# A change to a kernel

A Trainium2 kernel in raw Bass. Each change is traced through the code before it is run; then its result is given, and at the end why.

## The inputs

From the reference program:

~~~python
kernel_name = 'mk_gps_d1_gnn_r8_3b8bc5'
~~~

The reference program's inputs, by name, type and shape:

~~~text
x: float32 [1250, 512]
src: int32 [20000]
dst: int32 [20000]
edge_type_2: int32 [20000]
L0_gnn_basis1: float32 [30, 512, 512]
L0_gnn_att1: float32 [2, 30]
L0_gnn_gate_w1: float32 [2, 512, 1]
L0_gnn_root1: float32 [512, 512]
L0_gnn_bias1: float32 [512]
L0_gnn_basis2: float32 [30, 512, 512]
L0_gnn_att2: float32 [2, 30]
L0_gnn_gate_w2: float32 [2, 512, 1]
L0_gnn_root2: float32 [512, 512]
L0_gnn_bias2: float32 [512]
L0_mix_ln1_g: float32 [2, 512]
L0_mix_ln1_b: float32 [2, 512]
L0_mix_ln2_g: float32 [2, 512]
L0_mix_ln2_b: float32 [2, 512]
L0_mix_Wq: float32 [2, 512, 512]
L0_mix_bq: float32 [2, 512]
L0_mix_Wk: float32 [2, 512, 512]
L0_mix_bk: float32 [2, 512]
L0_mix_Wv: float32 [2, 512, 512]
L0_mix_bv: float32 [2, 512]
L0_mix_Wo: float32 [2, 512, 512]
L0_mix_bo: float32 [2, 512]
L0_mix_proj: float32 [2, 256, 64]
L0_mix_W1: float32 [2, 512, 2048]
L0_mix_b1: float32 [2, 2048]
L0_mix_W2: float32 [2, 2048, 512]
L0_mix_b2: float32 [2, 512]
L0_ffn_Wq: float32 [512, 1024]
L0_ffn_bq: float32 [1024]
L0_ffn_keys: float32 [8, 2, 256, 64]
L0_ffn_w_down: float32 [65536, 512]
L0_ffn_w_up: float32 [65536, 512]
~~~

## The kernel

This version passes the check below. Parts that the changes do not touch are left out, as marked.

~~~python
from contextlib import ExitStack
import concourse.bass as bass
from concourse import mybir
F32 = mybir.dt.float32
I32 = mybir.dt.int32
U32 = mybir.dt.uint32
ALU = mybir.AluOpType
ACT = mybir.ActivationFunctionType
AX = mybir.AxisListType.X
ds = bass.ds
NODES, DIM, EDGES = 1250, 512, 20000
P = 125
TILES = NODES // P
PAIRS = TILES // 2
# ... lines 15 to 27 left out
PKH, NKEYS, TOPK, HALF = 8, 256, 8, 64
SLOTS = PKH * TOPK
RING = 16
# ... lines 31 to 34 left out
def build(nc, a, out):
    with ExitStack() as ctx:
# ... lines 37 to 45 left out
        res_d = dram("res_d", [NODES, DIM])
        adj_zero = adj[0:CELLS, :].rearrange("(z p f w) o -> z p f (w o)", z=5, p=P, f=4)
        adj_2d = adj[0:CELLS, :].rearrange("(k r) o -> k (r o)", r=NODES)
        def tok(ap):
            return ap.rearrange("(t p) d -> p t d", p=P)
        h = sb("h", [P, TILES, DIM])
        ident = sb("ident", [128, 128])
        ones = sb("ones", [HEADS, P])
        zeros = sb("zeros", [128, 128])
# ... lines 55 to 61 left out
        qv = sb("qv", [128, 10200])
# ... lines 63 to 65 left out
        st6 = sb("st6", [P, TILES, 6])
        mv = sb("mv", [P, TILES, 2])
        rs = sb("rs", [P, 4, TILES])
        small = sb("small", [P, 408])
        psum = [ctx.enter_context(nc.psum_tensor(f"bank{i}", [128, 512], F32)) for i in range(8)]
        def view(region, at, shape, parts=128):
            n = 1
            for s in shape:
                n *= s
            v = region[0:parts, at:at + n]
            if len(shape) == 2:
                v = v.rearrange("p (a b) -> p a b", a=shape[0])
            if len(shape) == 3:
                v = v.rearrange("p (a b c) -> p a b c", a=shape[0], b=shape[1])
            return v
# ... lines 81 to 86 left out
        zst = view(stage, 0, [2, DIM], P)
# ... lines 88 to 111 left out
        wrel = qv[:, 0:8192].rearrange("p (l r k) -> p l r k", l=2, r=2)
        zrel = view(big, 0, [COLT, DIM], P)
        xroot = view(big, 10240, [TILES, DIM], P)
        x1 = view(big, 15360, [TILES, DIM], P)
# ... lines 116 to 118 left out
        gx = view(stage, 0, [2, DIM], P)
        gx_t = view(stage, 1024, [2, 4 * P])
        gate = small[:, 400:404].rearrange("p (j r) -> p j r", j=2)
        keybd = wflat[:, 4096:8192].rearrange("p (h n) -> p h n", h=PKH)
        wqf = wflat[:, 0:4096].rearrange("p (k n) -> p k n", k=KC)
        diags = view(stage, 2024, [DRING, P], P)
        res_p = view(stage, 3024, [2, DIM], P)
# ... lines 126 to 133 stand in the diff
        top_v = view(qv, 3072, [PKH, 2, TOPK], P)
        top_i = qv[0:P, 3200:3328].bitcast(U32).rearrange("p (h s k) -> p h s k", h=PKH, s=2)
        top_f = view(qv, 3328, [PKH, 2, TOPK], P)
        sums = view(qv, 3456, [PKH, TOPK * TOPK], P)
        best_v = view(qv, 3968, [PKH, TOPK], P)
        best_i = qv[0:P, 4032:4096].bitcast(U32).rearrange("p (h k) -> p h k", h=PKH)
        best_hi = qv[0:P, 4096:4160].bitcast(U32)
        best_lo = qv[0:P, 4160:4224].bitcast(U32)
        hi_f = view(qv, 4224, [PKH * TOPK], P)
        lo_f = view(qv, 4288, [PKH * TOPK], P)
        pick = view(qv, 4352, [PKH, TOPK, TOPK], P)
        pick_a = view(qv, 4864, [SLOTS], P)
        pick_b = view(qv, 4928, [SLOTS], P)
        slot_f = view(qv, 4992, [SLOTS], P)
        slots = qv[0:P, 5056:5120].bitcast(I32)
# ... lines 149 to 189 left out
        def hold_dve():
            holds[0] = (holds[0] + 1) % 12
            nc.vector.memset(tick[:, holds[0]:holds[0] + 1], 0.0)
# ... lines 193 to 195 left out
        def rsqrt(dve, s, n, src, c0, w, row=0):
            v, y, t = (rs[:, k, c0:c0 + w] for k in (1, row, 2))
            yi, vi = y.bitcast(I32), v.bitcast(I32)
            nc.vector.tensor_scalar(v, src, EPS_LN, None, ALU.add).then_inc(s, 1)
            dve.wait_ge(s, n + 1)
            nc.vector.tensor_scalar(yi, vi, -0.5, MAGIC, ALU.mult, ALU.add).then_inc(s, 1)
            n += 2
            for _ in range(4):
                dve.wait_ge(s, n)
                nc.vector.tensor_tensor(t, y, y, ALU.mult).then_inc(s, 1)
                dve.wait_ge(s, n + 1)
                nc.vector.tensor_tensor(t, t, v, ALU.mult).then_inc(s, 1)
                dve.wait_ge(s, n + 2)
                nc.vector.tensor_scalar(t, t, -0.5, 1.5, ALU.mult, ALU.add).then_inc(s, 1)
                dve.wait_ge(s, n + 3)
                nc.vector.tensor_tensor(y, y, t, ALU.mult).then_inc(s, 1)
                n += 4
            return n
        RSQ = 18
        LN0_DONE = 3 * TILES + RSQ
        def setup_pool():
            nc.gpsimd.memset(ident[:, :], 0.0).then_inc(s_const, 1)
            nc.gpsimd.memset(ones[:, :], 1.0).then_inc(s_const, 1)
            nc.gpsimd.memset(zeros[:, :], 0.0).then_inc(s_const, 1)
# ... lines 220 to 248 left out
        def setup_sp(sp):
            sp.dma_start(h[:, :, :], tok(a["x"])).then_inc(s_xin, 16)
# ... lines 251 to 261 left out
            sp.dma_start(tok(xn_d), h[:, :, :]).then_inc(s_xnw, 16)
            sp.wait_ge(s_const, 7)
            for n in range(5):
                sp.dma_start(adj_zero[n], zbuf.unsqueeze(1).to_broadcast([P, 4, CELLS // (20 * P)])).then_inc(s_adjz, 16)
            sp.wait_ge(s_adjz, 5 * 16)
            wo_load_sp(sp, 0)
        def setup_dve(dve):
# ... lines 269 to 271 left out
            nc.vector.tensor_scalar(e_f[:, 2, :], e_f[:, 2, :], 0.0, float(NODES), ALU.not_equal, ALU.mult).then_inc(s_cell, 1)
# ... lines 273 to 275 left out
            nc.vector.scalar_tensor_tensor(cell, e_f[:, 2, :], float(NODES), e_f[:, 0, :], ALU.mult, ALU.add).then_inc(s_cell, 1)
# ... lines 277 to 280 left out
            for t in range(TILES):
                nc.vector.bn_stats(st6[:, t, :], h[:, t, :]).then_inc(s_ln, 1)
            dve.wait_ge(s_ln, TILES)
            for t in range(TILES):
                nc.vector.bn_aggr(mv[:, t, :], st6[:, t, :]).then_inc(s_ln, 1)
            dve.wait_ge(s_ln, 2 * TILES)
            rsqrt(dve, s_ln, 2 * TILES, mv[:, :, 1], 0, TILES)
            dve.wait_ge(s_ln, 2 * TILES + RSQ)
            for t in range(TILES):
                nc.vector.tensor_scalar(h[:, t, :], h[:, t, :], mv[:, t, 0:1], rs[:, 0, t:t + 1], ALU.subtract, ALU.mult).then_inc(s_ln, 1)
        def merge_dve(dve, i):
            dve.wait_ge(s_cellb, 16)
            for n in range(CHUNK):
                part = big[0:P, ds(i * 4096 + P * n, P)]
                nc.vector.scalar_tensor_tensor(part, part, cell[:, ds(i * CHUNK + n, 1)], wmask,
                                               ALU.is_equal, ALU.mult, accum_out=code[:, ds(i * CHUNK + n, 1)]).then_inc(s_code, 1)
        def edge_index_dve(dve):
# ... lines 298 to 302 left out
            nc.vector.tensor_tensor(trash, trash, cell, ALU.subtract).then_inc(s_idx, 1)
            dve.wait_ge(s_idx, 2)
            nc.vector.tensor_tensor(trash, trash, flag, ALU.mult).then_inc(s_idx, 1)
            dve.wait_ge(s_idx, 3)
            nc.vector.tensor_tensor(e_idx[:, :], trash, cell, ALU.add).then_inc(s_idx, 1)
        def setup_pe(pe):
            pe.wait_ge(s_const, CONSTS)
            pe.wait_ge(s_cell, 4)
            nc.tensor.transpose(psum[0][:, 0:P], cell[:, 0:128], ident[0:P, 0:P])
            nc.tensor.transpose(psum[0][0:GROUPS - 128, 128:128 + P], cell[:, 128:GROUPS], ident[0:P, 0:P]).then_inc(s_cellp, 1)
        ADDS = dict(w=13 * 16, pj=32, pjT=1, pjS=4, stat=1 + 2 * TILES + RSQ, z=TILES, yT_pe=KC * PAIRS, yT=KC * PAIRS, q_pe=KC * PAIRS,
# ... lines 314 to 320 stand in the diff
        s_comb0 = sem("relation_sums_zeroed")
        s_basis = [sem(f"basis_ring_{n}") for n in range(4)]
        proj_st = ctx_flat[:, 0:256].rearrange("p (k d) -> p k d", k=2)
        W_LOADS = 12 * 16
        BLOCKS = 2 * BASES // PAIRS
        BRING = 4
        def sq1(ap):
            return ap.rearrange("p a b -> p (a b)")
# ... lines 329 to 341 left out
        def mlp_loads_sp(sp, l):
            sp.wait_ge(m["ctx"], l * ADDS["ctx"] + 4)
            sp.dma_start(w1_sb, a["L0_mix_W1"][l].rearrange("(k p) n -> p k n", p=128)).then_inc(m["mw"], 16)
            sp.dma_start(w2_sb, a["L0_mix_W2"][l].rearrange("(k p) n -> p k n", p=128)).then_inc(m["mw"], 16)
            sp.dma_start(b_2, a["L0_mix_b2"][l].partition_broadcast(P)).then_inc(m["mw"], 16)
        def bases_sp(sp, l=0):
            sp.wait_ge(m["hat"], 2 + 2 * TILES)
            sp.sem_inc(s_comb, 2 * BRING)
            with sp.Fori(0, PAIRS) as i:
                for n in range(BLOCKS):
                    gl, b = n // (BLOCKS // 2), n % (BLOCKS // 2)
# ... lines 353 to 356 left out
        def attn1_dve(dve, l):
            dve.wait_ge(m["pjT"], l * ADDS["pjT"] + 1)
            for s in range(2):
                rows = slice(64 * s, 64 * s + 64)
                nc.vector.memset(projbd[rows, FEATS * (1 - s):FEATS * (2 - s)], 0.0).then_inc(m["pjS"], 1)
                nc.vector.tensor_scalar(projbd[rows, FEATS * s:FEATS * s + FEATS], psum[7][rows, 0:FEATS], NORM, None,
                                        ALU.mult).then_inc(m["pjS"], 1)
            if l == 1:
                dve.wait_ge(g_sem[1]["z"], 4 + 2 * TILES)
                dve.wait_ge(g_sem[1]["st"], 16 + 16 * PAIRS)
# ... lines 367 to 371 left out
            for t in range(TILES):
                nc.vector.bn_stats(st6[:, t, :], h[:, t, :]).then_inc(m["stat"], 1)
            dve.wait_ge(m["stat"], l * ADDS["stat"] + 1 + TILES)
            for t in range(TILES):
                nc.vector.bn_aggr(mv[:, t, :], st6[:, t, :]).then_inc(m["stat"], 1)
# ... lines 377 to 382 left out
            with dve.Fori(0, PAIRS) as i:
                dve.wait_ge(m["yT_pe"], l * ADDS["yT_pe"] + i * KC + KC)
                for j in range(2):
                    nc.vector.tensor_scalar(zst[:, j, :], sq1(h[:, ds(i * 2 + j, 1), :]), mv[:, ds(i * 2 + j, 1), 0:1].rearrange("p a b -> p (a b)"),
                                            rs[:, 0, ds(i * 2 + j, 1)], ALU.subtract, ALU.mult).then_inc(m["z"], 1)
# ... lines 388 to 398 left out
                nc.vector.tensor_scalar(diag[:, ds(i * 2, 2), :, :].rearrange("p t s h -> p (t s h)"), psum[0][0:P, 0:32],
                                        0.5 * NORM * NORM, None, ALU.mult).then_inc(m["dg"], 1)
# ... lines 401 to 410 left out
            nc.vector.tensor_scalar(kmax_d, ident[0:HEADS, 0:HEADS], kmax_t, None, ALU.mult).then_inc(m["gmx"], 1)
# ... lines 412 to 415 left out
            nc.vector.tensor_tensor(kneg, diag[:, :, 1, :], kmax_all.unsqueeze(1).to_broadcast([P, TILES, HEADS]), ALU.add).then_inc(m["gmx"], 1)
# ... lines 417 to 483 left out
        def attn1_act(act, l):
            act.wait_ge(m["w"], l * ADDS["w"] + W_LOADS)
            with act.Fori(0, PAIRS) as i:
# ... lines 487 to 497 left out
                for n in range(8):
                    j, c = n // 4, n % 4
                    act.wait_ge(m["kmx"], l * ADDS["kmx"] + i * 8 + n + 1)
                    nc.scalar.activation(sq1(kdash[:, ds(i * 2 + j, 1), 512 * c:512 * c + 512]), psum[6 + n % 2][0:P, :],
                                         ACT.Copy).then_inc(m["kd"], 1)
# ... lines 503 to 537 left out
        def attn3_dve(dve, l):
            dve.wait_ge(m["ctx_pe"], l * ADDS["ctx_pe"] + 2 + TILES)
            with dve.Fori(0, PAIRS) as i:
                nc.vector.tensor_copy(q_st, q_t[:, :, ds(i * PT, PT)]).then_inc(m["qs"], 1)
                def normalize(j):
                    dve.wait_ge(m["o_pe"], l * ADDS["o_pe"] + i * 2 + j + 1)
                    for b in range(2):
                        nc.vector.reciprocal(rden[:, j, 4 * b:4 * b + 4].unsqueeze(2),
                                             psum[4 + b][0:P, 0:4 * (HD + 1)].rearrange("p (h d) -> p h d", h=4)[:, :, HD:HD + 1]).then_inc(m["rd"], 1)
                    dve.wait_ge(m["rd"], l * ADDS["rd"] + i * 4 + 2 * j + 2)
                    for b in range(2):
                        nc.vector.tensor_tensor(o_sb[:, j, 256 * b:256 * b + 256].rearrange("p (h d) -> p h d", h=4),
                                                psum[4 + b][0:P, 0:4 * (HD + 1)].rearrange("p (h d) -> p h d", h=4)[:, :, 0:HD],
                                                rden[:, j, 4 * b:4 * b + 4].unsqueeze(2).to_broadcast([P, 4, HD]), ALU.mult).then_inc(m["o"], 1)
                def residual(j):
                    ht = sq1(h[:, ds(i * 2 + j, 1), :])
                    dve.wait_ge(m["at_pe"], l * ADDS["at_pe"] + i * 2 + j + 1)
                    nc.vector.tensor_tensor(ht, psum[7][0:P, :], ht, ALU.add).then_inc(m["hat"], 1)
                    dve.wait_ge(m["hat"], l * ADDS["hat"] + i * 4 + 2 * j + 3)
                    nc.vector.tensor_tensor(ht, ht, b_o, ALU.add).then_inc(m["hat"], 1)
                for n in range(STEPS + 1):
                    if n < STEPS:
# ... lines 560 to 563 left out
                        nc.vector.scalar_tensor_tensor(qneg[:, n % 2, :], qmax[:, n % 2, :], -1.0,
                                                       diag[:, ds(i * 2 + j, 1), 0, 2 * c:2 * c + 2].rearrange("p o s -> p (o s)"),
                                                       ALU.mult, ALU.subtract).then_inc(m["qn"], 1)
# ... lines 567 to 574 left out
        def attn3_act(act, l):
            if l == 0:
                act.sem_inc(m["qT_pe"], 2)
            with act.Fori(0, PAIRS) as i:
                def turn(j):
                    act.wait_ge(m["oT_pe"], l * ADDS["oT_pe"] + i * 2 + j + 1)
                    nc.scalar.activation(o_t[:, j, :], psum[6][:, 0:4 * P], ACT.Copy).then_inc(m["oT"], 1)
                for n in range(STEPS):
                    act.wait_ge(m["qn"], l * ADDS["qn"] + i * STEPS + n + 1)
                    act.wait_ge(m["qT_pe"], l * ADDS["qT_pe"] + i * STEPS + n + 1)
                    for s in range(2):
                        op = nc.scalar.activation(qfeat[:, n % 2, FEATS * s:FEATS * s + FEATS], psum[n % 2][0:P, FEATS * s:FEATS * s + FEATS],
                                                  ACT.Exp, bias=qneg[:, n % 2, s:s + 1])
# ... lines 588 to 593 stand in the diff
            if l == 0:
                pe.sem_inc(m["qx"], 2)
            if l == 0:
# ... lines 597 to 599 left out
            if l == 0:
                pe.sem_inc(m["oT"], 1)
            if l == 0:
                pe.sem_inc(m["hat"], 2)
            with pe.Fori(0, PAIRS) as i:
                pe.wait_ge(m["qs"], l * ADDS["qs"] + i + 1)
                def out_proj(j):
                    pe.wait_ge(m["o"], l * ADDS["o"] + i * 4 + 2 * j + 4)
                    pe.wait_ge(m["oT"], l * ADDS["oT"] + i * 2 + j + 1)
                    for k in range(KC):
                        mm = nc.tensor.transpose(psum[6][:, P * k:P * k + P], o_sb[:, j, 128 * k:128 * k + 128], ident[0:P, 0:P])
                    mm.then_inc(m["oT_pe"], 1)
                def out_mm(j):
                    pe.wait_ge(m["oT"], l * ADDS["oT"] + i * 2 + j + 2)
                    pe.wait_ge(m["hat"], l * ADDS["hat"] + i * 4 + 2 * j + 1)
# ... lines 615 to 617 left out
                    mm.then_inc(m["at_pe"], 1)
                for n in range(STEPS + 2):
# ... lines 620 to 629 left out
                    if n >= 2:
# ... lines 631 to 634 left out
                        for s in range(2):
                            hh = 2 * c + s
                            for q in range(2):
                                mm = nc.tensor.matmul(psum[4 + hh // 4][0:P, (HD + 1) * (hh % 4):(HD + 1) * (hh % 4 + 1)],
                                                      qfeat_t[:, n % 2, P * (2 * s + q):P * (2 * s + q) + P], ctx_sb[:, 2 * hh + q, :],
                                                      start=(q == 0), stop=(q == 1), skip_group_check=True)
                        if c == KC - 1:
                            mm.then_inc(m["o_pe"], 1)
                out_proj(0)
# ... lines 644 to 655 stand in the diff
                ht = sq1(h[:, ds(i * 2 + j, 1), :])
                dve.wait_ge(m["f2_pe"], l * ADDS["f2_pe"] + i * 2 + j + 1)
                nc.vector.tensor_tensor(ht, psum[5 + j][0:P, :], ht, ALU.add).then_inc(m["hf"], 1)
# ... lines 659 to 682 stand in the diff
                    dve.wait_ge(s_comb, i * (2 * BLOCKS) + 2 * n + 2 * BRING)
# ... lines 684 to 698 stand in the diff
                for n in range(HH * half, HH * half + HH):
                    pe.wait_ge(m["f1"], l * ADDS["f1"] + i * HC + n + 1)
                    for k in range(KC):
# ... lines 702 to 707 stand in the diff
                            pe.wait_ge(m["f1"], l * ADDS["f1"] + i * HC + k + 5)
                        mm = nc.tensor.matmul(psum[5 + j][0:P, :], act_t[:, k % HH, P * j:P * j + P], w2_sb[:, k, :],
                                              start=(k == 0), stop=(k == HC - 1))
                    if half == 1:
                        mm.then_inc(m["f2_pe"], 1)
        def mlp_start_pe(pe, l):
            pe.wait_ge(m["mw"], l * ADDS["mw"] + 48)
            pe.wait_ge(m["hat"], l * ADDS["hat"] + 2 + 2 * TILES)
        def mlp_pe(pe):
# ... lines 717 to 735 stand in the diff
        OUT_DONE = 4 + 2 * TILES
        COMB_DONE = 2 * BRING + 2 * 2 * BASES
        b_g = b_v
        xin = view(stage, 2024, [2, DIM], P)
        def gcn_sp(sp, gl):
            g = g_sem[gl]
            if gl == 0:
# ... lines 743 to 749 left out
            sp.dma_start(root_sb, a[f"L0_gnn_root{gl + 1}"].rearrange("(k p) n -> p k n", p=128)).then_inc(g["w"], 16)
            for r in range(RELS):
                sp.dma_start(c_gate[:, :, r], a[f"L0_gnn_gate_w{gl + 1}"][r].rearrange("(k p) o -> p (k o)", p=128), allow_slow_non_contiguous=True).then_inc(g["w"], 16)
            sp.dma_start(b_g, a[f"L0_gnn_bias{gl + 1}"].partition_broadcast(P)).then_inc(g["w"], 16)
            if gl == 0:
                with sp.Fori(0, PAIRS) as i:
                    sp.wait_ge(g["xT_pe"], i * 2 + 2)
                    sp.dma_start(gx, tok(xn_d)[:, ds(i * 2, 2), :]).then_inc(g["x"], 16)
            sp.sem_inc(g["agg"], 2)
            with sp.Fori(0, PAIRS) as i:
# ... lines 760 to 773 stand in the diff
            pe.wait_ge(m["hf"], 2 + 2 * TILES)
            pe.sem_inc(g["z"], 4)
            pe.sem_inc(g["r"], 2)
            with pe.Fori(0, PAIRS) as i:
                pe.wait_ge(g["x"], (i + 1) * (16 if gl == 0 else 1))
                for j in range(2):
                    pe.wait_ge(g["gt"], i * 2 + j + 1)
                    for k in range(KC):
                        mm = nc.tensor.transpose(psum[j][:, P * k:P * k + P], gx[:, j, 128 * k:128 * k + 128], ident[0:P, 0:P])
# ... lines 783 to 801 left out
            with pe.Fori(0, PAIRS) as i:
                for j in range(2):
                    pe.wait_ge(s_slab[gl][j], i * 16 + 16)
# ... lines 805 to 808 left out
        def gcn_act(act, gl):
            g = g_sem[gl]
            act.sem_inc(g["gt"], 2)
            act.sem_inc(g["xT_pe"], 2)
            with act.Fori(0, PAIRS) as i:
                for j in range(2):
                    act.wait_ge(g["xT_pe"], i * 2 + j + 3)
                    nc.scalar.activation(gx_t[:, j, :], psum[j][:, 0:4 * P], ACT.Copy).then_inc(g["xT"], 1)
                for j in range(2):
# ... lines 818 to 820 left out
                    for r in range(RELS):
                        act.wait_ge(g["z_pe"], i * 6 + 3 * j + r + 1)
                        nc.scalar.activation(sq1(zrel[:, ds(i * 2 + (j + r * TILES), 1), :]), psum[2 + 3 * j + r][0:P, :], ACT.Identity,
                                             scale=gate[:, j, r:r + 1]).then_inc(g["z"], 1)
        def gcn_dve(dve, gl):
            g = g_sem[gl]
            dve.wait_ge(g["w"], 64)
            dve.sem_inc(g["st"], 16)
            if gl == 1:
                dve.wait_ge(g_sem[0]["out"], OUT_DONE)
            with dve.Fori(0, PAIRS) as i:
                if gl == 1:
                    dve.wait_ge(g["xT_pe"], i * 2 + 2)
                    nc.vector.tensor_copy(gx, x1[:, ds(i * 2, 2), :]).then_inc(g["x"], 1)
                for j in range(2):
                    dve.wait_ge(g["z_pe"], i * 6 + 3 * j + 3)
                    nc.vector.tensor_tensor(sq1(xroot[:, ds(i * 2 + j, 1), :]), psum[4 + 3 * j][0:P, :], b_g, ALU.add).then_inc(g["r"], 1)
            with dve.Fori(0, PAIRS) as i:
                if gl == 1:
                    dve.wait_ge(g["st"], i * 16 + 16)
                for j in range(2):
# ... lines 842 to 844 left out
                    nc.vector.tensor_tensor(dst, psum[j][0:P, :], sq1(xroot[:, ds(t, 1), :]), ALU.add).then_inc(g["out"], 1)
# ... lines 846 to 851 left out
        p_w, p_keys, p_keysT, p_keysS, p_res, p_h, p_ln, p_x, p_xT_pe, p_xT, p_q_pe, p_q, p_s_pe, p_top, p_exp, p_slots, p_vals, p_dn, p_up, p_diag, p_out = (
            sem("mem_" + n) for n in ("weights keys keysT_pe keys_placed residual_in h ln x xT_pe xT q_pe q s_pe top exp slots vals dots_done "
                                      "rows_added weights_placed taken").split())
        s_row = [sem(f"mem_row_{n}") for n in range(RING)]
# ... lines 856 to 860 left out
        QB = 4
        EXP_AT = 48
# ... lines 863 to 866 left out
        def mem_sp(sp):
            sp.wait_ge(m["gmx"], ADDS["gmx"] + 5)
            for half in range(2):
                for hh in range(PKH):
                    sp.dma_start(keys_st[:, 2 * hh:2 * hh + 2, HALF * half:HALF * half + HALF],
                                 a["L0_ffn_keys"][hh, half].rearrange("(n p) d -> p n d", p=128)).then_inc(p_keys, 16)
            sp.dma_start(wqf, a["L0_ffn_Wq"].rearrange("(k p) n -> p k n", p=128)).then_inc(p_w, 16)
            sp.dma_start(c_bqf, a["L0_ffn_bq"].rearrange("(h p) -> p h", p=128), allow_slow_non_contiguous=True).then_inc(p_w, 16)
            sp.wait_ge(m["hat"], ADDS["hat"] + 2 + 2 * TILES)
            sp.wait_ge(g_sem[1]["st"], 16 + 16 * PAIRS)
            sp.dma_start(res_p, tok(res_d)[:, 0:2, :]).then_inc(p_res, 16)
            def store(i, j):
                sp.wait_ge(p_out, i * 2 + (j + 2))
                sp.dma_start(tok(out)[:, ds(i * 2 + j, 1), :], acc_of[j].unsqueeze(1)).then_inc(s_out[j], 16)
            with sp.Fori(0, PAIRS - 1) as i:
                sp.wait_ge(p_h, i * 2 + 2)
                sp.dma_start(res_p, tok(res_d)[:, ds(i * 2 + 2, 2), :]).then_inc(p_res, 16)
# ... lines 884 to 889 left out
        def mem_pool(pool):
            pool.wait_ge(m["hat"], ADDS["hat"] + 2 + 2 * TILES)
            for s in range(2):
                nc.gpsimd.memset(keybd[64 * s:64 * s + 64, :, NKEYS * (1 - s):NKEYS * (2 - s)], 0.0).then_inc(p_keysS, 1)
            pool.sem_inc(p_up, RING)
            pool.sem_inc(s_hold, 1)
            pool.sem_inc(p_diag, 1)
            def tile(i, j):
                if j == 0:
                    pool.wait_ge(s_hold, i * (4 * SLOTS // HOLD) + 1)
                pool.wait_ge(p_slots, i * 2 + (j + 1))
                for n in range(2 * SLOTS):
                    s = n % SLOTS
                    if s % HOLD == 0:
                        if (s < RING) == (n < SLOTS):
                            pool.wait_ge(p_up, i * (2 * SLOTS) + (j * SLOTS + s + HOLD))
                        elif n < SLOTS:
                            pool.wait_ge(p_dn, i * (2 * SLOTS) + (j * SLOTS + s - RING + HOLD))
                        else:
                            pool.wait_ge(p_dn, i * (2 * SLOTS) + (j * SLOTS + SLOTS - RING + s + HOLD))
                        hold_pool().then_inc(s_hold, 1)
                    nc.gpsimd.indirect_dma_start(
                        out=ring[n % RING], out_offset=None, in_=a["L0_ffn_w_down" if n < SLOTS else "L0_ffn_w_up"],
                        in_offset=bass.IndirectOffsetOnAxis(ap=slots_of[j][:, s:s + 1], axis=0)).then_inc(s_row[n % RING], 16)
            with pool.Fori(0, PAIRS) as i:
                tile(i, 0)
                tile(i, 1)
        def mem_pe(pe):
            pe.wait_ge(p_keys, 16 * 2 * PKH)
            pe.wait_ge(m["hat"], ADDS["hat"] + 2 + 2 * TILES)
            for u in range(2 * PKH):
                mm = nc.tensor.transpose(psum[2 + u // 4][:, 128 * (u % 4):128 * (u % 4) + 128], keys_st[:, u, :], ident[:, :])
# ... lines 922 to 928 stand in the diff
            def scores(t, j, hh):
                pe.wait_ge(p_q, t * PKH + (j * PKH + hh + 1))
                pe.wait_ge(p_top, t * TOPN + (j * TOPN + 4 * max(hh - 1, 0) + 16))
                nc.tensor.matmul(psum[3 + hh % 2][0:P, :], pq_t[:, hh, :], keybd[:, hh, :], start=True, stop=True).then_inc(p_s_pe, 1)
            def queries(b):
                for hh in range(QB * b, QB * b + QB):
                    for k in range(KC):
                        mm = nc.tensor.matmul(psum[1 + b][:, P * (hh % QB):P * (hh % QB) + P], wqf[:, k, 128 * hh:128 * hh + 128],
                                              xl_t[:, P * k:P * k + P], start=(k == 0), stop=(k == KC - 1), skip_group_check=True)
                mm.then_inc(p_q_pe, 1)
# ... lines 939 to 947 stand in the diff
                for s in range(first, first + n):
                    pe.wait_ge(p_diag, t * SLOTS + (j * SLOTS + s + 2))
                    pe.wait_ge(s_row[s % RING], landed(t, j, SLOTS + s))
# ... lines 951 to 974 stand in the diff
            act.wait_ge(p_keysT, 1)
            act.wait_ge(p_w, 32)
            for s in range(2):
                for b in range(4):
# ... lines 979 to 991 stand in the diff
                act.wait_ge(p_exp, t * 2 + (2 * j + 1))
                nc.scalar.activation(probs.rearrange("p h k -> p (h k)"), probs.rearrange("p h k -> p (h k)"), ACT.Exp).then_inc(p_exp, 1)
            def place(t, j, first, n):
                if first == 0:
                    act.wait_ge(p_vals, t + (j + 1))
                for s in range(first, first + n):
# ... lines 998 to 1019 stand in the diff
            n = 16
            def step(ins, sync=True):
                nonlocal n
                ins.then_inc(p_top, 1)
                n += 1
                if sync:
                    dve.wait_ge(p_top, t * TOPN + n)
                    hold_dve()
            for hh in range(PKH):
                dve.wait_ge(p_s_pe, t * PKH + (hh + 1))
                hold_dve()
                for s in range(2):
                    step(nc.vector.max(top_v[:, hh, s, :], psum[3 + hh % 2][0:P, NKEYS * s:NKEYS * s + NKEYS]), sync=(s == 1))
                for s in range(2):
                    step(nc.vector.max_index(top_i[:, hh, s, :], top_v[:, hh, s, :], psum[3 + hh % 2][0:P, NKEYS * s:NKEYS * s + NKEYS]), sync=False)
            dve.wait_ge(p_top, t * TOPN + n)
            step(nc.vector.tensor_copy(top_f, top_i), sync=False)
            step(nc.vector.tensor_tensor(sums.rearrange("p h (i j) -> p h i j", i=TOPK), top_v[:, :, 0, :].unsqueeze(3).to_broadcast([P, PKH, TOPK, TOPK]),
                                         top_v[:, :, 1, :].unsqueeze(2).to_broadcast([P, PKH, TOPK, TOPK]), ALU.add))
            for hh in range(PKH):
                step(nc.vector.max(best_v[:, hh, :], sums[:, hh, :]), sync=(hh == PKH - 1))
            for hh in range(PKH):
                step(nc.vector.max_index(best_i[:, hh, :], best_v[:, hh, :], sums[:, hh, :]), sync=(hh == PKH - 1))
            bi = best_i.rearrange("p h k -> p (h k)")
            step(nc.vector.tensor_scalar(best_hi, bi, 3, None, ALU.logical_shift_right), sync=False)
            step(nc.vector.tensor_scalar(best_lo, bi, 7, None, ALU.bitwise_and))
            step(nc.vector.tensor_copy(hi_f, best_hi), sync=False)
            step(nc.vector.tensor_copy(lo_f, best_lo))
            for s, (where, got) in enumerate(((hi_f, pick_a), (lo_f, pick_b))):
                step(nc.vector.tensor_tensor(pick.rearrange("p h k j -> p (h k) j"), where.unsqueeze(2).to_broadcast([P, SLOTS, TOPK]),
                                             iota8.unsqueeze(1).to_broadcast([P, SLOTS, TOPK]), ALU.is_equal))
                step(nc.vector.tensor_tensor(pick, pick, top_f[:, :, s, :].unsqueeze(2).to_broadcast([P, PKH, TOPK, TOPK]), ALU.mult))
                step(nc.vector.tensor_reduce(got, pick.rearrange("p h k j -> p (h k) j"), AX, ALU.add))
            step(nc.vector.scalar_tensor_tensor(slot_f, pick_a, float(NKEYS), pick_b, ALU.mult, ALU.add))
            nc.vector.tensor_copy(slots_of[par], slot_f).then_inc(p_slots, 1)
            nc.vector.tensor_tensor(probs, best_v, best_v[:, :, 0:1].to_broadcast([P, PKH, TOPK]), ALU.subtract).then_inc(p_exp, 1)
            dve.wait_ge(p_exp, t * 2 + 2)
            step(nc.vector.tensor_reduce(prob_s, probs, AX, ALU.add))
            step(nc.vector.reciprocal(prob_s, prob_s))
            step(nc.vector.tensor_tensor(probs, probs, prob_s.unsqueeze(2).to_broadcast([P, PKH, TOPK]), ALU.mult))
# ... lines 1060 to 1077 stand in the diff
                dve.wait_ge(m["hf"], ADDS["hf"] + i * 4 + 6)
                for j in range(2):
                    ht = sq1(h[:, ds(i * 2 + j, 1), :])
                    nc.vector.tensor_tensor(ht, ht, res_p[:, j, :], ALU.add).then_inc(p_h, 1)
                dve.wait_ge(p_h, i * 2 + 2)
                hold_dve()
                for j in range(2):
                    nc.vector.bn_stats(st6[:, j, :], sq1(h[:, ds(i * 2 + j, 1), :])).then_inc(p_ln, 1)
                dve.wait_ge(p_ln, i * LN3 + 2)
                hold_dve()
                for j in range(2):
                    nc.vector.bn_aggr(mvm[:, j, :], st6[:, j, :]).then_inc(p_ln, 1)
# ... lines 1090 to 1102 stand in the diff
                dve.wait_ge(p_diag, i * (2 * SLOTS) + (j * SLOTS + 1))
                nc.vector.scalar_tensor_tensor(vals, inner, 0.0, probs.rearrange("p h k -> p (h k)"), ALU.max, ALU.mult).then_inc(p_vals, 1)
            def take(i, j):
                dve.wait_ge(s_out[j], i * 16 + 16)
                dve.wait_ge(p_up, i * (2 * SLOTS) + (RING + (j + 1) * SLOTS))
# ... lines 1108 to 1134 stand in the diff
            take(PAIRS - 1, 1)
        @block.sync
        def _(sp):
# ... lines 1138 to 1202 left out
~~~

## The check

Each version is built for the chip and then run in the instruction-level simulator with its race detector on. The run must end, and the outputs must be finite and agree with the reference within bounds. A version can fail by a data race, a semaphore race, a deadlock, NaN or inf, wrong values, a read of memory that it has not written, or a refusal by the build. The simulator fills memory that was never written with NaN and refuses most reads of bytes that still belong to an earlier tile.

## Change 1, to the kernel above

~~~diff
--- before.py
+++ after.py
@@ -126,8 +126,7 @@
         ring = [region[0:P, at + DIM * n:at + DIM * n + DIM] for region, at, count in ((qv, 5592, 9), (ctx_flat, 0, 2), (stage, 4048, 2), (big, 18384, 3))
                 for n in range(count)]
         mvm = small[:, 0:4].rearrange("p (j s) -> p j s", j=2)
-        xl = view(qv, 0, [DIM], P)
-        dot_scr = view(qv, 512, [DIM], P)
+        xl = view(qv, 0, [2, DIM], P)
         acc = view(qv, 1024, [DIM], P)
         xl_t = view(qv, 1536, [4 * P])
         pq_t = view(qv, 2048, [PKH, P])
@@ -314,7 +313,7 @@
                     sq=2 * KC * PAIRS, k=KC * PAIRS, k_pe=KC * PAIRS, v_pe=TILES, v=TILES, dg_pe=PAIRS, dg=PAIRS,
                     kd_pe=4 * TILES, kmx=4 * TILES, kd=4 * TILES, gmx=5, gmx_pe=2, kneg=1, kx=TILES, kf=TILES, ctx_pe=TILES, ctx=4,
                     qs=PAIRS, qd_pe=4 * TILES, qm=4 * TILES, qn=4 * TILES, qx=4 * TILES, qT_pe=4 * TILES, qT=4 * TILES, o_pe=TILES,
-                    rd=2 * TILES, o=2 * TILES, oT_pe=TILES, oT=TILES, at_pe=TILES, hat=2 * TILES, mw=48, ln2=(4 + RSQ) * PAIRS,
+                    rd=2 * TILES, o=2 * TILES, oT_pe=TILES, oT=TILES, at_pe=TILES, hat=2 * TILES, mw=48, ln2=2 * TILES + RSQ,
                     z2=TILES, y2_pe=KC * PAIRS, y2=KC * PAIRS, f1_pe=HC * PAIRS, f1=HC * PAIRS, f2_pe=TILES, hf=2 * TILES)
         m = {name: sem("mix_" + name) for name in ADDS}
         s_comb = sem("bases_added")
@@ -588,6 +587,10 @@
                     op.then_inc(m["qx"], 1)
                 turn(0)
                 turn(1)
+            if l == 0:
+                act.wait_ge(m["qs"], PAIRS)
+                nc.scalar.activation(qv[:, 0:8192].rearrange("p (a b) -> p a b", b=128), zeros[:, :].unsqueeze(1).to_broadcast([128, 64, 128]),
+                                     ACT.Copy).then_inc(s_comb0, 1)
         def attn3_pe(pe, l):
             pe.wait_ge(m["ctx"], l * ADDS["ctx"] + 4)
             pe.wait_ge(m["w"], l * ADDS["w"] + W_LOADS + 16)
@@ -644,12 +647,22 @@
                 out_mm(0)
                 out_proj(1)
                 out_mm(1)
-        LN2 = 4 + RSQ
+        LN2 = 2 * TILES + RSQ
         F1_BANKS = (2, 3, 4, 7)
-        def ffn_z(dve, l, i, mean, rstd):
+        def ln2_dve(dve, l):
+            n = l * ADDS["ln2"]
+            for t in range(TILES):
+                nc.vector.bn_stats(st6[:, t, :], h[:, t, :]).then_inc(m["ln2"], 1)
+            dve.wait_ge(m["ln2"], n + TILES)
+            for t in range(TILES):
+                nc.vector.bn_aggr(mv[:, t, :], st6[:, t, :]).then_inc(m["ln2"], 1)
+            dve.wait_ge(m["ln2"], n + 2 * TILES)
+            rsqrt(dve, m["ln2"], n + 2 * TILES, mv[:, :, 1], 0, TILES, row=3)
+            dve.wait_ge(m["ln2"], n + LN2)
+        def norm2(dve, l, i):
             dve.wait_ge(m["y2_pe"], l * ADDS["y2_pe"] + i * KC + KC)
             for j in range(2):
-                nc.vector.tensor_scalar(zst[:, j, :], sq1(h[:, ds(i * 2 + j, 1), :]), mean[j], rstd[j],
+                nc.vector.tensor_scalar(zst[:, j, :], sq1(h[:, ds(i * 2 + j, 1), :]), sq1(mv[:, ds(i * 2 + j, 1), 0:1]), rs[:, 3, ds(i * 2 + j, 1)],
                                         ALU.subtract, ALU.mult).then_inc(m["z2"], 1)
         def ffn_take(dve, l, i):
             for j in range(2):
@@ -659,24 +672,14 @@
                 dve.wait_ge(m["hf"], l * ADDS["hf"] + i * 4 + 2 * j + 3)
                 nc.vector.tensor_tensor(ht, ht, b_2, ALU.add).then_inc(m["hf"], 1)
         def mlp_dve(dve):
-            dve.wait_ge(m["qs"], PAIRS)
-            nc.vector.memset(qv[:, 0:8192], 0.0).then_inc(s_comb0, 1)
-            dve.wait_ge(s_comb0, 1)
             dve.wait_ge(s_att, 32)
             dve.wait_ge(m["hat"], 2 + 2 * TILES)
             dve.wait_ge(m["mw"], 48)
             dve.sem_inc(m["y2_pe"], KC)
-            with dve.Fori(0, PAIRS) as i:
-                for j in range(2):
-                    nc.vector.bn_stats(st6[:, j, :], sq1(h[:, ds(i * 2 + j, 1), :])).then_inc(m["ln2"], 1)
-                dve.wait_ge(m["ln2"], i * LN2 + 2)
-                hold_dve()
-                for j in range(2):
-                    nc.vector.bn_aggr(mv[:, j, :], st6[:, j, :]).then_inc(m["ln2"], 1)
-                dve.wait_ge(m["ln2"], i * LN2 + 4)
-                rsqrt(dve, m["ln2"], i * LN2 + 4, mv[:, 0:2, 1], 0, 2)
-                dve.wait_ge(m["ln2"], i * LN2 + LN2)
-                ffn_z(dve, 0, i, [mv[:, j, 0:1] for j in range(2)], [rs[:, 0, j:j + 1] for j in range(2)])
+            ln2_dve(dve, 0)
+            norm2(dve, 0, 0)
+            dve.wait_ge(s_comb0, 1)
+            def combine(i):
                 for n in range(BLOCKS):
                     gl, b = n // (BLOCKS // 2), n % (BLOCKS // 2)
                     dve.wait_ge(s_basis[n % BRING], i * (16 * BLOCKS // BRING) + 16 * (n // BRING) + 16)
@@ -684,15 +687,21 @@
                     for r in range(RELS):
                         nc.vector.scalar_tensor_tensor(wrel[:, gl, r, :], wreg[:, n % BRING, :], att_b[:, gl, ds(i * (BLOCKS // 2) + (r * BASES + b), 1)],
                                                        wrel[:, gl, r, :], ALU.mult, ALU.add).then_inc(s_comb, 1)
+            with dve.Fori(0, PAIRS - 1) as i:
+                combine(i)
+                norm2(dve, 0, i + 1)
                 ffn_take(dve, 0, i)
+            combine(PAIRS - 1)
+            ffn_take(dve, 0, PAIRS - 1)
             dve.wait_ge(m["hf"], 2 + 2 * TILES)
-        def ffn_pe(pe, l, i):
+        def ffn_turn_pe(pe, l, i):
             pe.wait_ge(m["z2"], l * ADDS["z2"] + i * 2 + 2)
             for c in range(KC):
                 for j in range(2):
                     mm = nc.tensor.transpose(psum[c // 2][:, 256 * (c % 2) + P * j:256 * (c % 2) + P * j + P],
                                              zst[:, j, 128 * c:128 * c + 128], ident[0:P, 0:P])
                 mm.then_inc(m["y2_pe"], 1)
+        def ffn_body_pe(pe, l, i, between=None):
             pe.wait_ge(m["y2"], l * ADDS["y2"] + i * KC + KC)
             pe.wait_ge(m["hf"], l * ADDS["hf"] + i * 4 + 2)
             for half in range(2):
@@ -702,6 +711,8 @@
                         mm = nc.tensor.matmul(psum[F1_BANKS[n % 4]][:, 0:PT], w1_sb[:, k, 128 * n:128 * n + 128], y_t[:, k, :],
                                               start=(k == 0), stop=(k == KC - 1))
                     mm.then_inc(m["f1_pe"], 1)
+                if half == 1 and between:
+                    between()
                 for j in range(2):
                     for k in range(HH * half, HH * half + HH):
                         if j == 0:
@@ -717,19 +728,25 @@
             mlp_start_pe(pe, 0)
             pe.sem_inc(m["f1"], 4)
             pe.sem_inc(m["hf"], 2)
-            with pe.Fori(0, PAIRS) as i:
-                ffn_pe(pe, 0, i)
-        def ffn_act(act, l, i):
+            ffn_turn_pe(pe, 0, 0)
+            with pe.Fori(0, PAIRS - 1) as i:
+                ffn_body_pe(pe, 0, i, between=lambda: ffn_turn_pe(pe, 0, i + 1))
+            ffn_body_pe(pe, 0, PAIRS - 1)
+        def ffn_scale_act(act, l, i):
             for c in range(KC):
                 act.wait_ge(m["y2_pe"], l * ADDS["y2_pe"] + i * KC + 2 * (c // 2) + 2 + KC)
                 nc.scalar.activation(y_t[:, c, :], psum[c // 2][:, 256 * (c % 2):256 * (c % 2) + PT], ACT.Identity,
                                      bias=c_b2[:, c:c + 1], scale=c_g2[:, c:c + 1]).then_inc(m["y2"], 1)
+        def ffn_gelu_act(act, l, i):
             for n in range(HC):
                 act.wait_ge(m["f1_pe"], l * ADDS["f1_pe"] + i * HC + n + 1)
                 nc.scalar.activation(act_t[:, n % HH, :], psum[F1_BANKS[n % 4]][:, 0:PT], ACT.Gelu, bias=c_h1[:, n:n + 1]).then_inc(m["f1"], 1)
         def mlp_act(act):
-            with act.Fori(0, PAIRS) as i:
-                ffn_act(act, 0, i)
+            ffn_scale_act(act, 0, 0)
+            with act.Fori(0, PAIRS - 1) as i:
+                ffn_gelu_act(act, 0, i)
+                ffn_scale_act(act, 0, i + 1)
+            ffn_gelu_act(act, 0, PAIRS - 1)
         g_names = "w x xT_pe xT gt_pe gt z_pe z r agg out xin st".split()
         g_sem = [{n: sem(f"gcn{gl}_{n}") for n in g_names} for gl in range(2)]
         s_slab = [[sem(f"gcn{gl}_slab_{j}") for j in range(2)] for gl in range(2)]
@@ -760,14 +777,13 @@
                 for j in range(2):
                     sp.wait_ge(g["agg"], i * 2 + j + 1)
                     sp.dma_start(slab[:, j, :, :], adj_2d[:, ds(i * PT + j * P, P)].rearrange("(c p) r -> p c r", p=P)).then_inc(s_slab[gl][j], 16)
-                if gl == 1:
-                    sp.wait_ge(g["out"], i * 4 + 8)
-                    sp.dma_start(tok(res_d)[:, ds(i * 2, 2), :], gx).then_inc(g["st"], 16)
         def gcn_x_act(act, gl):
             g = g_sem[gl]
             with act.Fori(0, PAIRS) as i:
                 act.wait_ge(g["out"], i * 4 + 4)
                 act.dma_start(xin, tok(a["x"])[:, ds(i * 2, 2), :]).then_inc(g["xin"], 16)
+                act.wait_ge(g["out"], i * 4 + 8)
+                act.dma_start(tok(res_d)[:, ds(i * 2, 2), :], gx).then_inc(g["st"], 16)
         def gcn_pe(pe, gl):
             g = g_sem[gl]
             pe.wait_ge(g["w"], 64)
@@ -922,7 +938,8 @@
             mm.then_inc(p_keysT, 1)
             pe.wait_ge(p_keysS, 2 + 8)
             mlp_start_pe(pe, 1)
-            ffn_pe(pe, 1, 0)
+            ffn_turn_pe(pe, 1, 0)
+            ffn_body_pe(pe, 1, 0)
             pe.wait_ge(p_w, 32)
             pe.sem_inc(p_top, 4 * 4)
             pe.sem_inc(p_out, 1)
@@ -939,9 +956,11 @@
             def turn(t, j):
                 pe.wait_ge(p_x, t + (j + 1))
                 for k in range(KC):
-                    mm = nc.tensor.transpose(psum[0][:, P * k:P * k + P], xl[:, 128 * k:128 * k + 128], ident[0:P, 0:P])
+                    mm = nc.tensor.transpose(psum[0][:, P * k:P * k + P], xl[:, j % 2, 128 * k:128 * k + 128], ident[0:P, 0:P])
                 mm.then_inc(p_xT_pe, 1)
                 pe.wait_ge(p_xT, t + (j + 1))
+                queries(0)
+                queries(1)
             def rows(t, j, first, n):
                 if first == 0:
                     pe.wait_ge(p_out, t + (j + 1))
@@ -951,24 +970,23 @@
                     nc.tensor.matmul(psum[7][0:P, :], diags[:, s % DRING, :], ring[s % RING], start=(s == 0), stop=(s == SLOTS - 1),
                                      skip_group_check=True).then_inc(p_up, 1)
             def tile(t, j):
-                turn(t, j + 1)
-                queries(0)
-                rows(t, j, 0, 4)
-                queries(1)
-                rows(t, j, 4, 4)
-                for hh in range(PKH):
+                scores(t, j + 1, 0)
+                scores(t, j + 1, 1)
+                for hh in range(2, PKH):
+                    rows(t, j, 2 * hh - 4, 2)
                     scores(t, j + 1, hh)
-                    rows(t, j, 8 + 2 * hh, 2)
-                rows(t, j, 8 + 2 * PKH, SLOTS - 8 - 2 * PKH)
+                rows(t, j, 2 * PKH - 4, SLOTS - 2 * PKH + 4)
             turn(0, 0)
-            queries(0)
-            queries(1)
             for hh in range(PKH):
                 scores(0, 0, hh)
             with pe.Fori(0, PAIRS - 1) as i:
-                ffn_pe(pe, 1, i + 1)
+                turn(i * 2, 1)
+                ffn_turn_pe(pe, 1, i + 1)
+                ffn_body_pe(pe, 1, i + 1)
                 tile(i * 2, 0)
+                turn(i * 2, 2)
                 tile(i * 2, 1)
+            turn(TILES - 2, 1)
             tile(TILES - 2, 0)
             rows(TILES - 1, 0, 0, SLOTS)
         def mem_act(act):
@@ -979,13 +997,15 @@
                     rows = slice(64 * s, 64 * s + 64)
                     nc.scalar.activation(keybd[rows, 2 * b:2 * b + 2, NKEYS * s:NKEYS * s + NKEYS],
                                          psum[2 + b][rows, :].rearrange("p (h m) -> p h m", h=2), ACT.Copy).then_inc(p_keysS, 1)
-            ffn_act(act, 1, 0)
+            ffn_scale_act(act, 1, 0)
+            ffn_gelu_act(act, 1, 0)
             def turn(t, j):
                 act.wait_ge(p_xT_pe, t + (j + 1))
                 nc.scalar.activation(xl_t, psum[0][:, 0:4 * P], ACT.Copy).then_inc(p_xT, 1)
-            def queries(t, j, b):
-                act.wait_ge(p_q_pe, t * 2 + (2 * j + b + 1))
-                for hh in range(QB * b, QB * b + QB):
+                for hh in range(PKH):
+                    b = hh // QB
+                    if hh % QB == 0:
+                        act.wait_ge(p_q_pe, t * 2 + (2 * j + b + 1))
                     nc.scalar.activation(pq_t[:, hh, :], psum[1 + b][:, P * (hh % QB):P * (hh % QB) + P], ACT.Identity,
                                          bias=c_bqf[:, hh:hh + 1]).then_inc(p_q, 1)
             def exps(t, j):
@@ -998,22 +1018,19 @@
                     act.wait_ge(p_up, t * SLOTS + (j * SLOTS + s - DRING + 1 + RING))
                     nc.scalar.activation(diags[:, s % DRING, :], ident[0:P, 0:P], ACT.Copy, scale=vals[:, s:s + 1]).then_inc(p_diag, 1)
             def tile(t, j):
-                turn(t, j + 1)
-                place(t, j, 0, 4)
-                queries(t, j + 1, 0)
-                place(t, j, 4, 4)
-                queries(t, j + 1, 1)
-                place(t, j, 8, EXP_AT - 8)
+                place(t, j, 0, EXP_AT)
                 exps(t, j + 1)
                 place(t, j, EXP_AT, SLOTS - EXP_AT)
             turn(0, 0)
-            queries(0, 0, 0)
-            queries(0, 0, 1)
             exps(0, 0)
             with act.Fori(0, PAIRS - 1) as i:
-                ffn_act(act, 1, i + 1)
+                turn(i * 2, 1)
+                ffn_scale_act(act, 1, i + 1)
+                ffn_gelu_act(act, 1, i + 1)
                 tile(i * 2, 0)
+                turn(i * 2, 2)
                 tile(i * 2, 1)
+            turn(TILES - 2, 1)
             tile(TILES - 2, 0)
             place(TILES - 1, 0, 0, SLOTS)
         def top_steps(dve, t, par, emit=True):
@@ -1060,18 +1077,7 @@
         TOPN = 4 * PKH + 2 + 2 * PKH + 4 + 6 + 1 + 3
         def mem_dve(dve):
             dve.wait_ge(m["hat"], ADDS["hat"] + 2 + 2 * TILES)
-            n = ADDS["ln2"]
-            for t in range(TILES):
-                nc.vector.bn_stats(st6[:, t, :], h[:, t, :]).then_inc(m["ln2"], 1)
-            dve.wait_ge(m["ln2"], n + TILES)
-            for t in range(TILES):
-                nc.vector.bn_aggr(mv[:, t, :], st6[:, t, :]).then_inc(m["ln2"], 1)
-            dve.wait_ge(m["ln2"], n + 2 * TILES)
-            rsqrt(dve, m["ln2"], n + 2 * TILES, mv[:, :, 1], 0, TILES, row=3)
-            dve.wait_ge(m["ln2"], n + 2 * TILES + RSQ)
-            def norm2(i):
-                ffn_z(dve, 1, i, [mv[:, ds(i * 2 + j, 1), 0:1].rearrange("p a b -> p (a b)") for j in range(2)],
-                      [rs[:, 3, ds(i * 2 + j, 1)] for j in range(2)])
+            ln2_dve(dve, 1)
             def finish(i):
                 ffn_take(dve, 1, i)
                 dve.wait_ge(p_res, i * 16 + 16)
@@ -1090,13 +1096,12 @@
                 dve.wait_ge(p_ln, i * LN3 + 4)
                 rsqrt(dve, p_ln, i * LN3 + 4, mvm[:, :, 1], 0, 2)
                 dve.wait_ge(p_ln, i * LN3 + LN3)
-            def prepare(t, j):
-                nc.vector.tensor_scalar(xl, sq1(h[:, ds(t, 1), :]), mvm[:, j, 0:1], rs[:, 0, j:j + 1], ALU.subtract, ALU.mult).then_inc(p_x, 1)
-                top_steps(dve, t, j)
+            def norm3(t, j):
+                nc.vector.tensor_scalar(xl[:, j, :], sq1(h[:, ds(t, 1), :]), mvm[:, j, 0:1], rs[:, 0, j:j + 1], ALU.subtract, ALU.mult).then_inc(p_x, 1)
             def dots(i, j, first=0, n=SLOTS):
                 for s in range(first, first + n):
                     dve.wait_ge(s_row[s % RING], landed(i * 2, j, s))
-                    nc.vector.tensor_tensor_reduce(out=ring[s % RING], in0=ring[s % RING], in1=xl, scale=1.0, scalar=0.0,
+                    nc.vector.tensor_tensor_reduce(out=ring[s % RING], in0=ring[s % RING], in1=xl[:, j, :], scale=1.0, scalar=0.0,
                                                    op0=ALU.mult, op1=ALU.add, accum_out=inner[:, s:s + 1]).then_inc(p_dn, 1)
             def weigh(i, j):
                 dve.wait_ge(p_dn, i * (2 * SLOTS) + ((j + 1) * SLOTS))
@@ -1108,27 +1113,31 @@
                 nc.vector.tensor_tensor(acc_of[j], psum[7][0:P, :], sq1(h[:, ds(i * 2 + j, 1), :]), ALU.add).then_inc(p_out, 1)
             for n in range(TOPK):
                 nc.vector.memset(iota8[:, n:n + 1], float(n)).then_inc(m["ln2"], 1)
-            dve.wait_ge(m["ln2"], ADDS["ln2"] + 2 * TILES + RSQ + TOPK)
+            dve.wait_ge(m["ln2"], ADDS["ln2"] + LN2 + TOPK)
             dve.sem_inc(s_out[0], 16)
             dve.sem_inc(s_out[1], 16)
-            norm2(0)
+            norm2(dve, 1, 0)
             finish(0)
-            prepare(0, 0)
+            norm3(0, 0)
+            top_steps(dve, 0, 0)
             with dve.Fori(0, PAIRS - 1) as i:
-                norm2(i + 1)
+                norm3(i * 2 + 1, 1)
+                norm2(dve, 1, i + 1)
                 dots(i, 0)
                 weigh(i, 0)
-                prepare(i * 2 + 1, 1)
+                top_steps(dve, i * 2 + 1, 1)
                 take(i, 0)
                 dots(i, 1, 0, TAKE_AT)
                 finish(i + 1)
+                norm3(i * 2 + 2, 0)
                 dots(i, 1, TAKE_AT, SLOTS - TAKE_AT)
                 weigh(i, 1)
-                prepare(i * 2 + 2, 0)
+                top_steps(dve, i * 2 + 2, 0)
                 take(i, 1)
+            norm3(TILES - 1, 1)
             dots(PAIRS - 1, 0)
             weigh(PAIRS - 1, 0)
-            prepare(TILES - 1, 1)
+            top_steps(dve, TILES - 1, 1)
             take(PAIRS - 1, 0)
             dots(PAIRS - 1, 1)
             weigh(PAIRS - 1, 1)
~~~

### Trace

1. Hunks in order.
- `xl` becomes `[2, DIM]` at qv 0:1024 and `dot_scr` goes.
- `ADDS["ln2"]` goes from 110 to 2*10+18 = 38.
- ACT, not DVE, zeroes qv 0:8192 and increments `s_comb0`.
- `ln2_dve` and `norm2` use `st6`, `mv` and `rs` row 3 in both layers.
- `mlp_dve` is pipelined: `combine(i)`, `norm2(i+1)`, `ffn_take(i)`.
- `ffn_pe` splits into `ffn_turn_pe` (banks 0, 1) and `ffn_body_pe`. `ffn_act` splits into scale and gelu parts.
- The `res_d` store moves from SP to ACT.
- In the memory phase, `turn` on PE absorbs `queries(0)` and `queries(1)` (banks 1, 2), and ACT's `turn` absorbs the eight `pq_t` evacuations. `turn(i*2, 1)` now stands before the FFN of pair i+1, and `prepare` splits into `norm3` and `top_steps`.

2. Can `xl[:, 1]` hit a live `dot_scr`? The dots write `out=ring[s % RING]`, and `acc` starts at 1024, so the range is free. `norm3(i*2+1, 1)` follows `weigh(i-1, 1)`, whose `p_dn` wait covers all dots of that slot. `norm3(i*2+2, 0)` follows `weigh(i, 0)`. PE's transposes of each slot precede the scores that `top_steps` waited for. Closed.

3. `mvm` and `rs[:, 0, 0:2]` are rewritten by `finish(i+1)`. `norm3(2i+1, 1)` reads them before that call, and `norm3(2i+2, 0)` right after it, behind `p_ln`. The last odd tile reads them after the loop, with no finish in between. Values are right.

4. Layer-0 ln2: bn_stats count 10, bn_aggr 20, rsqrt 38. Layer 1 starts at 38, then `iota8` is awaited at 38+38+8, matching its eight memsets. The statistics come from `h` before any FFN add, and each tile is normalised before its own `ffn_take`. Closed.

5. Zeroing on ACT waits `m["qs"] >= 5`, the last copy out of `q_t`. DVE waits `s_comb0 >= 1` before the first `combine`. `zeros` comes from Pool; PE waits `s_const` and ACT depends on PE. The full map of qv in attention is left out, so no fault is claimed there.

6. Layer-0 FFN on PE. The turn for pair 0 writes banks 0 and 1, and the body waits `y2 >= 4`. In the body for i, `between` runs the turn of i+1 after all f1 matmuls. Bank 1 was read by ACT's scale i, and `pe.wait_ge(m["y2"], i*KC+KC)` at the body's start closes that. `y_t` is rewritten only after `y2_pe` of i+1, which follows the last f1 matmul in PE order. `zst` for i+1 waits `y2_pe >= (i+1)*4+4`, four seeded plus every transpose through pair i. DVE's `norm2(i+1)` needs nothing from f2 of i, so no cycle forms. For i = 3 the turn is of pair 4, and the last body has none. Closed.

7. Store on ACT: `xin` i is loaded at out >= 4i+4, then the store waits out >= 4i+8, when pair i is done. DVE's pair i+1 needs st = 16(i+1)+16, and ACT has issued that store before it loads `xin` i+1. No cycle. SP loses its wait on `g["out"]`; the loads that follow `gcn_sp(1)` are left out, so this stays open without a verdict.

8. Memory phase, banks 0 and 1. First trip i = 0 on PE:
- `turn(0, 1)`: transposes into psum[0], waits `p_xT >= 2`, then `queries(0)` into psum[1] and `queries(1)` into psum[2], each with `p_q_pe` +1.
- `ffn_turn_pe(pe, 1, 1)`: `pe.wait_ge(m["z2"], 10+2+2)`, then c = 0, 1 into psum[0] and c = 2, 3 into psum[1].

ACT meanwhile runs `turn(0, 1)`. It copies psum[0], waits `p_q_pe >= 3`, reads psum[1] for hh 0..3, waits `p_q_pe >= 4`, reads psum[2] for hh 4..7, then runs `ffn_scale_act`.

Question: what holds PE's c = 2 transpose until ACT has read psum[1] for hh 0..3?

9. Candidates.
- `p_xT` is incremented before those four reads, so it covers psum[0] only.
- `p_q`, incremented by those reads, is awaited only in `scores`, which on PE comes later, in `tile(i*2, 0)`.
- `y2` is awaited in `ffn_body_pe`, after the transposes.
- `z2` comes from DVE's `norm2(1, 1)`. DVE's path there is `norm3(1, 1)`, then a wait on `y2_pe` through pair 0. Neither needs ACT's reads of tile 1's queries.

No edge exists. PE may write columns 0:250 and 256:506 of psum[1] while or before ACT reads columns 0:500 of the same bank. The Trainium skill's PSUM page says a TensorE write and a ScalarE read on one bank and quadrant at once raise a collision and are not arbitrated, so semaphores must guard the bank.

10. Was this ordered before the change? The old loop started with `ffn_pe` right after scores whose `p_q` waits reached the last query (hh = 7), which put ACT's reads of banks 1 and 2 first. Moving `turn(i*2, 1)` ahead of the FFN removed that cover. Bank 2 stays safe: the first f1 matmul follows `y2`, which ACT increments after all its query reads.

11. Middle and last trips: i = 2 and i = 3 have the same sequence, with the same missing edge. `turn(i*2, 2)` is followed by `tile`, whose scores wait on `p_q`, so it is sound. `turn(TILES-2, 1)` after the loop is likewise followed by scores.

12. Could a hang come earlier? `turn(2i, 1)` needs `p_x >= 2i+2`, from `norm3(2i+1, 1)` at the top of DVE's body. `turn(2i, 2)` needs 2i+3, after `take(i, 0)` and `finish(i+1)`, which need rows of tile 2i and the FFN already issued. `rows(t, j, 2*hh-4, 2)` runs hh = 2..7 over rows 0..11, then 52 from row 12, total 64. No hang found.

13. Weighing: the missing order on psum[1] holds on every schedule as an absent happens-before edge, though in time ACT may well finish its four copies during `queries(1)`. A detector that follows semaphores should report it in the first memory-loop trip. The unseen SP loads are a lesser risk of the same kind. The forecast is a data race on psum[1].

Verdict before the run: it fails with a data race (chance of passing: 12 in 100).

### Result

The version failed with a data race.

~~~text
PsumBankConflict: PSUM bank conflict (core 0): PE WRITE(bank1) and the earlier Activation READ(bank1) both use PSUM bank 1, partitions 0-31, and nothing orders them: the earlier instruction is Activation instruction #814 and engine PE is only synchronized with Activation instructions through #810.
Prior Instruction I-5967 : ACT Activation out=[dt.float32@qv_set+2423:[[10200, 128], [1, 125]]] in=[dt.float32@bank1_set+375:[[512, 128], [1, 125]], dt.float32@cols_set+51:[[64, 128], [1, 1]], 1, 0] func=ActivationFunctionType.Identity  update:S[mem_q]++1
Current Instruction I-3226 :  PE Matmult out=[dt.float32@bank1_set:[[512, 128], [1, 125]]] in=[dt.float32@ident_set:[[128, 125], [1, 125]], dt.float32@stage_set+256:[[5120, 125], [1, 128]]] start_tensor_calc=True stop_tensor_calc=True is_transpose=True tile_size=(128, 128) tile_position=(0, 0) 
~~~

## Trying a fix

Steps 8 and 9 found this: the transpose into bank1 is `ffn_turn_pe` at c = 2. The unordered read, Activation #814 at bank1+375 into qv+2423, is the `pq_t` copy of hh = 3, since 375 is 3*P. PE is synchronized only through #810.

~~~diff
--- before.py
+++ after.py
@@ -982,4 +982,5 @@
             with pe.Fori(0, PAIRS - 1) as i:
                 turn(i * 2, 1)
+                pe.wait_ge(p_q, i * (2 * PKH) + (PKH + QB))
                 ffn_turn_pe(pe, 1, i + 1)
                 ffn_body_pe(pe, 1, i + 1)
~~~

`p_q` has no seed, and ACT adds eight per tile. The fourth copy of tile 2i+1 brings it to 16i+12, so the wait covers every bank 1 read. ACT makes those copies before `ffn_scale_act`, and they need only queries PE has already issued, so no cycle forms. `y2` guards bank 2 and `z2` follows the score reads. A later fault in the memory loop, hidden until now, remains the main risk. Chance of passing: 80 in 100.

The patched version passed the check.

The run confirms that the wait for the fourth copy's count closes the report and that the loop then ends with right values; the patched version was not run on a chip. The patch cures the fault. It also holds the c = 0 and c = 1 transposes into bank 0, which do not need it; the same wait placed before c = 2, for the calls in this loop only, would spare them, though that form was not run. The reads for hh 4..7 stay free.

## Why change 1 failed

A write to a PSUM bank must be ordered after another engine's last read of the same bank and quadrant. The wait may stand at the writer or earlier in its queue. It may count an increment of that read or of a later compute instruction in the reader's queue, or the order may come through waits on a third engine. By the Trainium skill's PSUM page, overlap in one bank and quadrant raises an error and spoils the read; a late read takes overwritten queries. Before the change, the `p_q` waits of `scores` ahead of `ffn_pe` gave that order. A chip run could be harmed when ACT lags.

The trace in hindsight. The forecast before the change was run was right, and steps 8 to 10 decided it.

Step 13 placed the report in the first memory-loop trip; the message prints no trip, so that is likely only. The doubt of step 7, about SP loads in left-out lines, is settled for the simulator: the patched version keeps the store on ACT and passes. The no-hang finding of step 12 is settled the same way. Step 5 left the full map of qv open, and that too raised no complaint.

To carry over. When a block that writes a PSUM bank is moved ahead of the waits that used to precede it, find the last read of each bank by another engine and check that some wait ahead of the writer still covers it, directly or through other engines; a semaphore raised by an earlier copy on the reader's queue does not cover later reads.
